# A change to a kernel

A Trainium2 kernel in raw Bass. Each change is traced through the code before it is run; then its result is given, and at the end why.

## The inputs

The reference program's inputs, by name, type and shape:

~~~text
x: float32 [2048, 128]
adj: float32 [2048, 2048]
L0_gnn_W: float32 [128, 128]
L0_gnn_bias: float32 [128]
L0_gnn_b: float32 [1]
L0_ffn_gate_w: float32 [128, 16]
L0_ffn_gate_b: float32 [16]
L0_ffn_w1: float32 [16, 128, 256]
L0_ffn_w2: float32 [16, 128, 256]
L0_ffn_w3: float32 [16, 256, 128]
L1_gnn_W1: float32 [64, 128]
L1_gnn_W2: float32 [64, 64]
L1_gnn_W3: float32 [64, 128]
L1_gnn_U1: float32 [2, 128, 128]
L1_gnn_U2: float32 [2, 128, 128]
L1_gnn_ln_g: float32 [128]
L1_gnn_ln_b: float32 [128]
L1_ffn_Wr: float32 [128, 8]
L1_ffn_br: float32 [8]
L1_ffn_W1: float32 [8, 128, 256]
L1_ffn_b1: float32 [8, 256]
L1_ffn_W2: float32 [8, 256, 128]
L1_ffn_b2: float32 [8, 128]
L1_ffn_gamma: float32 [128]
L1_ffn_beta: float32 [128]
~~~

## The kernel

This version passes the check below. Parts that the changes do not touch are left out, as marked.

~~~python
import math
from contextlib import ExitStack
import concourse.bass as bass
from concourse import mybir
ALU = mybir.AluOpType
ACT = mybir.ActivationFunctionType
F32 = mybir.dt.float32
BF16 = mybir.dt.bfloat16
I32 = mybir.dt.int32
U32 = mybir.dt.uint32
AX_X = mybir.AxisListType.X
P = 128
N = 2048
D = 128
NT = N // P
CH = 512
NC = N // CH
TPC = CH // P
LN_EPS = 1e-5
class Chain:
    def __init__(self, eng, sem):
        self.eng, self.sem, self.base, self.n = eng, sem, 0, 0
    def mark(self, ins):
        ins.then_inc(self.sem, 1)
        self.n += 1
    def sync(self):
        self.eng.wait_ge(self.sem, self.base + self.n)
    def link(self, ins):
        self.mark(ins)
        self.sync()
# ... lines 31 to 37 left out
def bcast(ap, shape):
    return ap.to_broadcast(shape)
def build(nc, x, adj, L0_gnn_W, L0_gnn_bias, L0_gnn_b, L0_ffn_gate_w, L0_ffn_gate_b, L0_ffn_w1,
# ... lines 41 to 43 left out
    with ExitStack() as ctx:
        def sb(name, shape, dt=F32):
            return ctx.enter_context(nc.sbuf_tensor(name, shape, dt))
        def sem(name):
            return ctx.enter_context(nc.semaphore(name))
# ... lines 49 to 55 stand in the diff
        var = sb("var", [P, NT])
        tmp16 = sb("tmp16", [P, NT])
        rstd = sb("rstd", [P, NT])
        newt = sb("newt", [P, NT])
        ident = sb("ident", [P, P])
        identb = sb("identb", [P, P], BF16)
        ones = sb("ones", [P, P])
# ... lines 63 to 67 left out
        bank = ctx.enter_context(nc.psum_tensor("bank", [P, 8, CH], F32))
        resflat = res[:, :, :].rearrange("p t d -> p (t d)")
        def carve(*sizes):
            at, views = 0, []
            for s in sizes:
                views.append(big[:, at:at + s])
                at += s
            assert at <= 16384
            return views
# ... lines 77 to 86 left out
        def inv_std(ch, ts=slice(0, NT)):
            inv_root(ch, rstd[:, ts], var[:, ts], newt[:, ts])
        def mean_var(ch, ts=slice(0, NT), eps=LN_EPS):
# ... lines 90 to 97 left out
        def transpose_in(pe, src, ready, value, done, banks=(4, 5, 6, 7)):
            if ready is not None:
                pe.wait_ge(ready, value)
            for c, b in enumerate(banks):
                for i in range(TPC):
                    mm = nc.tensor.transpose(bank[:, b, i * P:(i + 1) * P], src[:, c * TPC + i, :], ident[:, :])
                mm.then_inc(done, 1)
        PR = 2 * CH
        EB = 4
# ... lines 107 to 119 stand in the diff
        bs = sb("bs", [P, 1])
        rs = sb("rs", [P, TPC])
        onesb = sb("onesb", [P, 2], BF16)
# ... lines 123 to 128 stand in the diff
        adj_ld = [sem(f"adj_ld{k}") for k in range(NS)]
        TS = 4
# ... lines 131 to 142 stand in the diff
        MB = (2 * N + E * (SB - 1)) // SB
        MAXB = N // SB
        NB = 4
        W = D + 4
        (wb1, wb2, wb3, xs, xsT, sil, gb, yb) = carve(
# ... lines 148 to 161 left out
        xgT, gatew, gateb, upper = part(CH), part(E), part(E), part(P)
        gl = part(NT * E).rearrange("p (t e) -> p t e", t=NT)
# ... lines 164 to 166 left out
        csum_done, tail_set, payload, dest_ready = (sem("b_" + v) for v in ("csum_done", "tail_set", "payload",
                                                                           "dest_ready"))
        oh = part(2 * TPC * E).rearrange("p (k t e) -> p k t e", k=2, t=TPC)
        ohs = part(NT * E).rearrange("p (t e) -> p t e", t=NT)
        cum = part((NT + 1) * E).rearrange("p (t e) -> p t e", t=NT + 1)
        slotno = part(TPC * E).rearrange("p (t e) -> p t e", t=TPC)
        posf = part(2 * NT).rearrange("p (k t) -> p k t", k=2)
        gsm = part(4 * NT).rearrange("p (k t) -> p k t", k=4)
        iotai, iotaf, first_row = part(MB).bitcast(I32), part(MB), part(E)
        tab = part(8 * E).rearrange("p (k e) -> p k e", k=8)
        rows_m = part(6 * MB).rearrange("p (k m) -> p k m", k=6)
# ... lines 178 to 185 stand in the diff
        xs_dram = nc.dram_tensor("xs_scratch", (E * REG + SB, W), F32).ap()
        ys_dram = nc.dram_tensor("ys_scratch", (2 * N + MB * SB, D), F32).ap()
        tail = hacc[:, :, :].rearrange("p t d -> p (t d)")[:, 0:2 * W]
        tail3 = tail.rearrange("p (a d) -> p a d", a=2)
        csum, glb = part(E), part(TPC * E).rearrange("p (t e) -> p t e", t=TPC)
# ... lines 191 to 194 left out
        w_ready = sem("b_w_ready")
        scattered = [sem(f"b_scattered{k}") for k in range(2)]
# ... lines 197 to 202 left out
        (ld_g, ln_ready, xg_ready, xT_done, xT_out, gl_done, l21, e21, oh_ready, rank_done, pos_ready,
         block_ready, at_ready, tail_ready, rsum_done, rsum_out, rsum_in) = (sem("b_" + v) for v in (
# ... lines 205 to 207 left out
        b_ld, b_xld, b_st = ([sem(f"{v}{k}") for k in range(NB)] for v in ("b_ld", "b_xld", "b_st"))
        b_got = [sem(f"b_got{c}") for c in range(NC)]
        zeroed = sem("zeroed")
        (t_done, t_out, h_done, sil_done, g_ready, d_done, y_out, b_x) = (sem("b_" + v) for v in (
# ... lines 212 to 221 left out
        negb = sb("negb", [P, P], BF16)
        c_ld, c_ldg, c_wt, c_wt_out, c_id = (sem("c_" + v) for v in ("ld", "ldg", "wt", "wt_out", "id"))
        def load_y(eng, k):
            for j in range(NB):
                eng.wait_ge(b_st[j], 32 * ((MB - 1 - j) // NB + 1))
            rows = ys_dram[k * N:(k + 1) * N, :].rearrange("(p t) d -> p t d", t=NT)
            for c in range(NC):
                ts = slice(c * TPC, (c + 1) * TPC)
# ... lines 230 to 235 stand in the diff
            for _ in range(times):
                nc.tensor.matmul(bank[:, b, :], identb[:, :], adjT[:, 0, 0:CH], start=True, stop=True)
        with nc.Block() as block:
            @block.sync
            def _(sp):
# ... lines 241 to 243 left out
                sp.dma_start(wraw, L0_gnn_W).then_inc(ld_w, 16)
                sp.dma_start(biasb, bcast(L0_gnn_bias.rearrange("(a n) -> a n", a=1), [P, D])).then_inc(ld_bias, 16)
                sp.dma_start(gatew, L0_ffn_gate_w).then_inc(ld_g, 16)
                sp.dma_start(gateb, bcast(L0_ffn_gate_b.rearrange("(a n) -> a n", a=1), [P, E])).then_inc(ld_g, 16)
# ... lines 248 to 267 left out
                zero_rows(sp, slice(E * REG, E * REG + SB)).then_inc(zeroed, 16)
# ... lines 269 to 282 left out
                sp.wait_ge(bias_in, NC)
# ... lines 284 to 287 left out
            def _(pool):
# ... lines 289 to 296 left out
                ch.mark(nc.gpsimd.memset(ident[:, :], 0.0))
                ch.link(nc.gpsimd.memset(identb[:, :], 0.0))
                for m in (ident, identb):
                    nc.gpsimd.affine_select(out=m[:, :], in_=m[:, :], compare_op=ALU.not_equal, fill=1.0, base=0,
# ... lines 301 to 306 stand in the diff
                nc.gpsimd.iota(iotai, pattern=[[1, MB]], base=0, channel_multiplier=0).then_inc(consts, 1)
                nc.gpsimd.iota(toki, pattern=[[1, NT]], base=0, channel_multiplier=NT).then_inc(consts, 1)
                nc.gpsimd.iota(trashi, pattern=[[1, 2]], base=N, channel_multiplier=2).then_inc(consts, 1)
                nc.gpsimd.memset(tail, 0.0).then_inc(consts, 1)
                pool.wait_ge(consts, 4)
                nc.gpsimd.affine_select(out=upper, in_=ones[:, :], compare_op=ALU.is_gt, fill=0.0, base=0,
                                        pattern=[[1, P]], channel_multiplier=-1).then_inc(consts, 1)
# ... lines 314 to 320 stand in the diff
                                            ALU.add).then_inc(bias_in, 1)
                for u in range(NS, NC * NC):
                    load(u)
                for c in range(NC):
                    pool.wait_ge(pos_ready, c + 1)
                    pool.wait_ge(payload, c + 1)
                    pool.wait_ge(xg_ready, (c + 1) * TPC)
                    for t in range(c * TPC, (c + 1) * TPC):
# ... lines 329 to 336 stand in the diff
                for t in range(NT):
                    d = adjT[:, t, t * P:(t + 1) * P]
                    nc.gpsimd.tensor_tensor(d, d, identb[:, :], ALU.add).then_inc(c_id, 1)
                for m in range(MB):
# ... lines 341 to 346 left out
            def _(dve):
                ch = Chain(dve, ach_v)
                def norms(tiles):
                    ts = slice(tiles.start, tiles.stop)
                    for t in tiles:
                        dve.wait_ge(ld_x[t // TPC], 16)
                        ch.mark(nc.vector.bn_stats(stats[:, t, :], res[:, t, :]))
                    ch.sync()
                    mean_var(ch, ts, 0.0)
# ... lines 356 to 387 stand in the diff
                        t = c * TPC + i
                        dve.wait_ge(x_done, t + 1)
                        ch.mark(nc.vector.bn_stats(stats[:, t, :], res[:, t, :]))
                def ln_of(c):
                    ts = slice(c * TPC, (c + 1) * TPC)
# ... lines 393 to 403 left out
                def gate(c):
                    ts = slice(c * TPC, (c + 1) * TPC)
                    b4 = [P, 2, TPC, E]
                    dve.wait_ge(gl_done, c + 1)
                    ch.sync()
# ... lines 409 to 415 stand in the diff
                        ch.mark(nc.vector.max(m8[:, t, :], gl[:, t, :]))
                    ch.sync()
                    nc.vector.tensor_tensor(gsm[:, 0, ts], m8[:, ts, 1], m8[:, ts, 0], ALU.subtract).then_inc(l21, 1)
                    for t in range(ts.start, ts.stop):
                        ch.mark(nc.vector.max_index(i8[:, t, :], m8[:, t, :], gl[:, t, :]))
# ... lines 421 to 432 left out
                def pay(c):
# ... lines 434 to 441 left out
                    ch.link(nc.vector.reciprocal(rows[:, :, W0], gsm[:, 2, ts]))
                    nc.vector.scalar_tensor_tensor(out=rows[:, :, DW], in0=gsm[:, 1, ts], scalar=-1.0, in1=rows[:, :, W0],
                                                   op0=ALU.add, op1=ALU.mult).then_inc(payload, 1)
                def place(c):
                    ts = slice(c * TPC, (c + 1) * TPC)
# ... lines 447 to 464 stand in the diff
                    dve.wait_ge(exp_done, q + 1)
# ... lines 466 to 481 stand in the diff
                        ch.mark(nc.vector.tensor_copy(tail3[:, :, TOK], trashi))
                        ch.link(nc.vector.tensor_copy(iotaf, iotai))
                        ch.link(nc.vector.tensor_scalar(first_row, iotaf[:, 0:E], float(REG), None, ALU.mult))
                        nc.vector.memset(tail3[:, :, E0], -1.0).then_inc(tail_set, 1)
                    if q == 6:
# ... lines 487 to 493 stand in the diff
                        settle(c - 1)
                        ln_of(c - 1)
# ... lines 496 to 498 left out
                        gate(c - 1)
                    if c and p == 5:
# ... lines 501 to 507 stand in the diff
                ln_end(NC - 1)
                gate(NC - 1)
                pay(NC - 1)
                place(NC - 1)
                (COUNT, BLOCKS, LAST_, STEP_C, TAIL, SHIFT) = range(6)
                (SLOT_, BE_, BS_, AT_) = range(4)
# ... lines 514 to 520 stand in the diff
                                                bcast(tab[:, STEP_C, 0:MAXB].unsqueeze(1), [P, E, MAXB]), ALU.is_gt))
                ch.link(nc.vector.tensor_reduce(tab[:, BLOCKS, :], cnt3, AX_X, ALU.add))
                ch.link(nc.vector.tensor_tensor_scan(tab[:, LAST_, :], ones[:, 0:E], tab[:, BLOCKS, :], 0.0, ALU.mult,
                                                     ALU.add))
                ch.link(nc.vector.tensor_tensor(cm, bcast(tab[:, LAST_, :].unsqueeze(1), bm), bcast(iotaf.unsqueeze(2), bm),
# ... lines 526 to 555 left out
                for m in range(MB):
# ... lines 557 to 562 left out
                    if m + 1 < MB:
                        target(m + 1)
                for c in range(NC):
                    take_rows(c)
                ch.sync()
# ... lines 568 to 578 stand in the diff
                        if c >= 2:
                            act.wait_ge(scattered[c % 2], 16 * 2 * TPC * (c // 2))
                        nc.scalar.activation(xg[:, t % (2 * TPC), 0:D], res[:, t, :], ACT.Identity, bias=nmr[:, t:t + 1],
                                             scale=rstd[:, t:t + 1]).then_inc(xg_ready, 1)
# ... lines 583 to 586 left out
                def take_xgT(c):
                    act.wait_ge(xT_done, c + 1)
                    if c:
# ... lines 590 to 598 stand in the diff
                    c, p = divmod(q, NP)
                    act.wait_ge(s_done, q + 1)
                    if q >= 2:
                        act.wait_ge(exp_done, q - 1)
                    nc.scalar.activation(e1[:, q % 2, :], bank[:, 2 * (q % 2):2 * (q % 2) + 2, :].rearrange(
                        "p k n -> p (k n)"), ACT.Tanh, scale=bs[:, 0:1]).then_inc(s_free, 1)
                    act.wait_ge(s_free, q + 1)
# ... lines 606 to 624 stand in the diff
                act.wait_ge(tail_ready, 1)
                for e in range(1, E, 2):
# ... lines 627 to 631 left out
                def take_xT(m):
# ... lines 633 to 635 left out
                    nc.scalar.activation(xsT[:, m % 2, :], bank[:, m % 2, 0:SB], ACT.Copy).then_inc(t_out, 1)
# ... lines 637 to 643 left out
                def take_y(m):
# ... lines 645 to 648 left out
                    for a in range(2):
                        nc.scalar.activation(yb[:, m % NB, a, :], bank[:, 6 + m % 2, a * P:(a + 1) * P], ACT.Copy,
                                             scale=wy[:, m % NB, a:a + 1]).then_inc(y_out, 1)
# ... lines 652 to 673 left out
                nc.scalar.activation(wkk[:, :].rearrange("p (r k) -> p r k", r=2),
                                     bcast(bank[:, 4, 0:DA].unsqueeze(1), [P, 2, DA]), ACT.Copy).then_inc(c_wt_out, 1)
                act.wait_ge(c_wt, 2)
                nc.scalar.activation(raw2[0:DA, DA:2 * DA], bank[0:DA, 5, 0:DA], ACT.Copy).then_inc(c_wt_out, 1)
# ... lines 678 to 681 left out
                nc.scalar.activation(wqq[:, :].rearrange("p (r k) -> p r k", r=2),
                                     bcast(bank[:, 2, 0:DA].unsqueeze(1), [P, 2, DA]), ACT.Copy).then_inc(c_wt_out, 1)
                load_y(act, 1)
                act.wait_ge(rsum_done, NC + 1)
                nc.scalar.activation(rowsum[:, :], bank[:, 1, 0:NT], ACT.Copy).then_inc(rsum_in, 1)
            @block.tensor
            def _(pe):
                def turn_wn(c):
                    if c:
                        pe.wait_ge(wnT_out, c)
                    for i in range(TPC):
                        t = c * TPC + i
                        pe.wait_ge(wn_ready, t + 1)
                        mm = nc.tensor.transpose(bank[:, 5, i * P:(i + 1) * P], wn[:, t, :], ident[:, :])
                    mm.then_inc(wnT_done, 1)
                def score(q):
                    c, p = divmod(q, NP)
                    if c == 0:
                        pe.wait_ge(wnT_out, p // 2 + 1)
                    if q >= 2:
                        pe.wait_ge(s_free, q - 1)
                    for k in range(2):
                        jt = 2 * p + k
                        mm = nc.tensor.matmul(bank[:, 2 * (q % 2) + k, :], xnT[:, jt * P:(jt + 1) * P],
                                              xnT[:, c * CH:(c + 1) * CH], start=True, stop=True)
                    mm.then_inc(s_done, 1)
# ... lines 708 to 738 stand in the diff
                        pe.wait_ge(x_done, c * TPC + TPC)
                        mm = nc.tensor.transpose(bank[:, 4 + c % 2, i * P:(i + 1) * P], res[:, t, :], ident[:, :])
                    mm.then_inc(xT_done, 1)
                def gate_logits(c):
# ... lines 743 to 751 stand in the diff
                    last = c == NC - 1
                    if c == 0:
# ... lines 754 to 792 stand in the diff
                        gate_logits(c - 1)
                    if c and p == 5:
                        rank(c - 1)
                def add_rows(c):
                    for jt in range(NT):
# ... lines 798 to 804 stand in the diff
                rank(NC - 1)
                for c in range(1, NC):
# ... lines 807 to 842 left out
                nc.tensor.transpose(bank[:, 4, 0:DA], raw[0:DA, :], ident[0:DA, 0:DA]).then_inc(c_wt, 1)
                nc.tensor.transpose(bank[0:DA, 5, 0:DA], raw2[0:DA, 0:DA], ident[0:DA, 0:DA]).then_inc(c_wt, 1)
# ... lines 845 to 854 left out
                pe.wait_ge(y_out, 2 * MB)
# ... lines 856 to 862 left out
        ROUNDS = (4, 5)
# ... lines 864 to 888 left out
        cum = sb("cum", [P, G, 8 * max(ROUNDS)])
# ... lines 890 to 892 left out
        Z = sb("Z", [P, 2, G])
# ... lines 894 to 909 left out
        def names(prefix, *n):
            return [sem(prefix + "_" + x) for x in n]
# ... lines 912 to 933 left out
        HCD = HD // P
# ... lines 935 to 968 left out
        with nc.Block() as block:
            @block.sync
            def _(sp):
# ... lines 972 to 978 left out
                sp.dma_start(b2all.rearrange("p e d -> p (e d)"),
                             bcast(L1_ffn_b2.rearrange("(a e) d -> a (e d)", a=1), [P, ED * D])).then_inc(d_ld, 16)
# ... lines 981 to 985 left out
                sp.dma_start(brb, bcast(L1_ffn_br.rearrange("(a n) -> a n", a=1), [P, ED])).then_inc(d_ld, 16)
                for c in range(NC):
                    sp.wait_ge(d_out, c + 1)
                    sp.dma_start(out.rearrange("(t p) d -> p t d", p=P)[:, c * TPC:(c + 1) * TPC, :],
                                 res[:, c * TPC:(c + 1) * TPC, :]).then_inc(d_store, 16)
                sp.wait_ge(d_store, 16 * NC)
            @block.gpsimd
            def _(pool):
# ... lines 994 to 999 left out
                for q in range(NC):
# ... lines 1001 to 1005 left out
                    pool.drain()
                    nc.gpsimd.tensor_copy(parts[:, 1, ts, :], hB)
                    pool.drain()
                    nc.gpsimd.tensor_tensor(parts[:, 2, ts, :], hB, parts[:, 1, ts, :], ALU.subtract).then_inc(ab_fin, 1)
                for t in range(NT):
                    if t % (NT // 2) == 0:
                        pool.wait_ge(flags_up, 2 * (NC + 1 + t // (NT // 2)))
                    nc.gpsimd.tensor_tensor(res[:, t, :], res[:, t, :], lnb[:, :], ALU.add).then_inc(c_resb, 1)
# ... lines 1014 to 1017 left out
                def after_first(g, s):
# ... lines 1019 to 1026 left out
                    pool.drain()
                    nc.gpsimd.tensor_tensor(B(B_B, s), B(B_Y, s), B(B_R1, s), ALU.subtract)
                    nc.gpsimd.tensor_scalar(B(B_TG, s), BI(B_TG, s), 1.0 / SLOPE, None, ALU.mult)
                    pool.drain()
                    nc.gpsimd.tensor_scalar(B(B_U, s), BI(B_B, s), -1.0 / SLOPE, ONE + FIRST * OCTAVE, ALU.mult, ALU.add)
                    pool.drain()
                    nc.gpsimd.tensor_tensor(B(B_U, s), B(B_U, s), B(B_TG, s), ALU.add)
                    pool.drain()
# ... lines 1035 to 1037 left out
                def after_second(g, s):
# ... lines 1039 to 1045 left out
                    pool.drain()
                    nc.gpsimd.tensor_tensor(B(B_Y, s), B(B_C, s), B(B_T2, s), ALU.mult)
                    nc.gpsimd.tensor_scalar(B(B_C, s), B(B_C, s), -1.0, N + 0.5, ALU.mult, ALU.add)
                    pool.drain()
                    nc.gpsimd.tensor_tensor(B(B_B, s), B(B_Y, s), B(B_R2, s), ALU.subtract)
                    nc.gpsimd.tensor_scalar(BI(B_C, s), BI(B_C, s), -1.0, 2.0 * ONE, ALU.mult, ALU.add)
                    pool.drain()
                    nc.gpsimd.tensor_scalar(B(B_U, s), BI(B_B, s), -1.0 / SLOPE, None, ALU.mult)
                    nc.gpsimd.tensor_scalar(B(B_C, s), B(B_C, s), REACH * OCTAVE, None, ALU.mult)
                    pool.drain()
                    nc.gpsimd.tensor_tensor(B(B_TG, s), B(B_TG, s), B(B_C, s), ALU.add)
                    pool.drain()
                    nc.gpsimd.tensor_tensor(B(B_U, s), B(B_U, s), B(B_TG, s), ALU.add)
                    pool.drain()
                    nc.gpsimd.tensor_scalar(BI(B_TB + g % 2, s), B(B_U, s), ONE + OCTAVE, ONE - 9.5 * OCTAVE, ALU.min, ALU.max
                                            ).then_inc(found, 1)
                def norm_of(ts):
# ... lines 1063 to 1066 left out
                    pool.drain()
# ... lines 1068 to 1070 left out
                    pool.drain()
                    nc.gpsimd.tensor_tensor(t_, t_, t_, ALU.mult)
                    pool.drain()
                    nc.gpsimd.tensor_tensor(v_, v_, t_, ALU.add)
                    pool.drain()
                    nc.gpsimd.tensor_scalar(y_.bitcast(I32), v_.bitcast(I32), -0.5, MAGIC, ALU.mult, ALU.add)
                    pool.drain()
                    for _ in range(3):
                        nc.gpsimd.tensor_tensor(n_, v_, y_, ALU.mult)
                        pool.drain()
                        nc.gpsimd.tensor_tensor(n_, n_, y_, ALU.mult)
                        pool.drain()
                        nc.gpsimd.tensor_scalar(n_, n_, -0.5, 1.5, ALU.mult, ALU.add)
                        pool.drain()
                        nc.gpsimd.tensor_tensor(y_, y_, n_, ALU.mult)
                        pool.drain()
                def first_norm(tiles):
# ... lines 1088 to 1090 left out
                    pool.drain()
                    for t in tiles:
                        nc.gpsimd.tensor_tensor(lnu[:, t, :], lnu[:, t, :], lng[:, :], ALU.mult)
                    pool.drain()
                    for t in tiles:
                        nc.gpsimd.tensor_tensor(res[:, t, :], res[:, t, :], lnu[:, t, :], ALU.add).then_inc(d_res, 1)
# ... lines 1097 to 1125 left out
            def _(dve):
# ... lines 1127 to 1478 left out
                def two_norms(ts):
                    tiles = range(ts.start, ts.stop)
# ... lines 1481 to 1550 left out
                def finish(c):
                    ts = slice(c * TPC, (c + 1) * TPC)
                    dve.wait_ge(d_yn, (c + 1) * TPC)
                    ch.link(nc.vector.tensor_tensor(y[:, ts, :], y[:, ts, :], bcast(gam.unsqueeze(1), [P, TPC, D]),
                                                    ALU.mult))
                    nc.vector.tensor_tensor(res[:, ts, :], res[:, ts, :], y[:, ts, :], ALU.add).then_inc(d_out, 1)
# ... lines 1557 to 1573 left out
            def _(act):
                act.wait_ge(c_xn, 1)
                for c in range(NC):
                    for t in range(c * TPC + 2, (c + 1) * TPC):
                        nc.scalar.activation(h[:, t, :], res[:, t, :], ACT.Identity, bias=nmr[:, t:t + 1],
                                             scale=rstd[:, t:t + 1]).then_inc(c_xn_a, 1)
# ... lines 1580 to 1592 left out
                def exp(n, g, s):
# ... lines 1594 to 1600 left out
                    nc.scalar.activation(prob[:, b, s, :], bank[:, 0:4, :].rearrange("p b n -> p (b n)"), ACT.Exp,
                                         bias=negm[:, b, s:s + 1], accum_out=Z[:, b, s:s + 1]).then_inc(p_ready, 1)
# ... lines 1603 to 1645 left out
                def take_pv(g):
# ... lines 1647 to 1650 left out
                    for s in range(G):
                        nc.scalar.activation(xa2[:, g * G + s, :], bank[:, 7, s * P:(s + 1) * P], ACT.Copy,
                                             scale=fsc[:, g % 2, s:s + 1]).then_inc(xa_out, 1)
# ... lines 1654 to 1738 left out
                def norm(c):
                    act.wait_ge(d_nmr, c + 1)
                    for t in range(c * TPC, (c + 1) * TPC):
                        nc.scalar.activation(y[:, t, :], y[:, t, :], ACT.Identity, bias=nmr[:, t:t + 1],
                                             scale=rstd[:, t:t + 1]).then_inc(d_yn, 1)
                act.wait_ge(d_w1, 4)
                for c in range(NC):
                    for u in range(2 * HCD):
# ... lines 1747 to 1750 left out
                        nc.scalar.activation(hid[:, c % 2, u, :], bank[:, v % 4, :], ACT.Gelu,
                                             bias=db1[:, u // HCD, u % HCD:u % HCD + 1]).then_inc(d_hid, 1)
# ... lines 1753 to 1757 left out
            def _(pe):
# ... lines 1759 to 1844 left out
                def turn_mk(n, g, ks):
                    gg = n * NG + g
                    for k in ks:
# ... lines 1848 to 1852 left out
                        for j in range(4):
                            jt = 4 * q + j
# ... lines 1855 to 2071 left out
~~~

## The check

Each version is built for the chip and then run in the instruction-level simulator with its race detector on. The run must end, and the outputs must be finite and agree with the reference within bounds. A version can fail by a data race, a semaphore race, a deadlock, NaN or inf, wrong values, a read of memory that it has not written, or a refusal by the build. The simulator fills memory that was never written with NaN and refuses most reads of bytes that still belong to an earlier tile.

## Change 1, to the kernel above

~~~diff
--- before.py
+++ after.py
@@ -49,7 +49,8 @@
         adjT = sb("adjT", [P, NT, N], BF16)
         big = sb("big", [P, 16384])
         res = sb("res", [P, NT, D])
-        xn = sb("xn", [P, NT, D])
+        xrows = sb("xrows", [P, NT * (D + 1)])
+        xn = xrows[:, 0:NT * D].rearrange("p (t d) -> p t d", t=NT)
         xnT = sb("xnT", [P, N])
         stats = sb("stats", [P, NT, 6])
         mean = sb("mean", [P, NT])
@@ -107,13 +108,14 @@
         AHEAD = 3
         NP = NT // 2
         NQ = NC * NP
-        slots_lo, e1, e2, pm, acc, yT, wraw, wT = carve(
+        slots_lo, e1, e2, pm, cmp_room, cnt_room, wraw, wT = carve(
             4 * CH * TPC // 2, 2 * PR, EB * PR, 4 * PR, PR, CH, D, D)
         slot = [v.bitcast(BF16).rearrange("p (s n) -> p s n", s=TPC) for v in
                 [slots_lo[:, k * 2 * CH:(k + 1) * 2 * CH] for k in range(4)] +
                 [w[:, k * 2 * CH:(k + 1) * 2 * CH] for w in (kk, qq) for k in range(2)]]
         NS = len(slot)
         wn = xa2
+        xw = xrows[:, :].rearrange("p (t d) -> p t d", t=NT)
         e1 = e1.rearrange("p (s n) -> p s n", s=2)
         e2 = e2.rearrange("p (s n) -> p s n", s=EB)
         pm = pm.rearrange("p (s n) -> p s n", s=4)
@@ -123,6 +125,7 @@
         lnb = sb("lnb", [P, D])
         biasb = lnb[:, :]
         nmr = sb("nmr", [P, NT])
+        ratio = nmr
         v2, y2, t2 = (sb(s, [P, 2, NT]) for s in ("v2", "y2", "t2"))
         ld_w, ld_b, ld_bias = sem("ld_w"), sem("ld_b"), sem("ld_bias")
         ld_x = [sem(f"ld_x{c}") for c in range(NC)]
@@ -131,12 +134,18 @@
         adj_turned = [sem(f"adj_turned{k}") for k in range(TS)]
         consts = sem("consts")
         ach_v, ach_a, ach_p = sem("ach_v"), sem("ach_a"), sem("ach_p")
-        wn_ready, nmr_ready, xn_ready, wnT_done, wnT_out, wT_done, wT_out, bias_in = (sem("a_" + s) for s in (
-            "wn_ready", "nmr_ready", "xn_ready", "wnT_done", "wnT_out", "wT_done", "wT_out", "bias_in"))
+        wn_ready, ratio_ready, xw_done, xw_out, xw_one, wnT_done, wnT_out, wT_done, wT_out, bias_in = (
+            sem("a_" + s) for s in ("wn_ready", "ratio_ready", "xw_done", "xw_out", "xw_one", "wnT_done", "wnT_out",
+                                    "wT_done", "wT_out", "bias_in"))
         s_done, s_free, exp_done, pm_ready, pm_used = (sem("a_" + s) for s in (
             "s_done", "s_free", "exp_done", "pm_ready", "pm_used"))
-        acc_done, sum_done, sum_read, yT_out, proj_done, x_done = (sem("a_" + s) for s in (
-            "acc_done", "sum_done", "sum_read", "yT_out", "proj_done", "x_done"))
+        sum_read, x_done = sem("a_sum_read"), sem("a_x_done")
+        def rows_of(c, i):
+            if i < TPC - 1:
+                return bank[:, 4 + c % 2, i * (D + 1):(i + 1) * (D + 1)]
+            return bank[:, 6 + c % 2, 0:D + 1]
+        def xw_bank(k):
+            return bank[:, 7, k * D:(k + 1) * D]
         E, H = L0_ffn_w1.shape[0], L0_ffn_w1.shape[2]
         HC = H // P
         SB = 2 * P
@@ -178,8 +187,8 @@
         pos = part(2 * NT).bitcast(U32).rearrange("p (k t) -> p k t", k=2)
         block_e, block_at = part(MB).bitcast(I32), part(MB).bitcast(I32)
         tail_at = part(E).bitcast(I32)
-        cmp_ = acc[:, 0:MB * E]
-        cnt3 = yT[:, 0:E * MAXB].rearrange("p (e j) -> p e j", e=E)
+        cmp_ = cmp_room[:, 0:MB * E]
+        cnt3 = cnt_room[:, 0:E * MAXB].rearrange("p (e j) -> p e j", e=E)
         (TOK, E0, W0, DW) = range(D, W)
         xg = xa2[:, :, :].rearrange("p t d -> p (t d)")[:, 0:2 * TPC * W].rearrange("p (t d) -> p t d", t=2 * TPC)
         REG = N + SB
@@ -230,6 +239,8 @@
                 eng.dma_start(yg[:, k, ts, :], rows[:, ts, :]).then_inc(b_got[c], 16)
         def pair_of(jp, c):
             return adjT[:, 2 * jp:2 * jp + 2, c * CH:(c + 1) * CH]
+        def tile_at(ap, t):
+            return ap[:, t * P:(t + 1) * P]
         def two(ap):
             return ap.rearrange("p (k n) -> p k n", k=2)
         def keep_busy(b, times):
@@ -301,6 +312,8 @@
                                             pattern=[[-1, P]], channel_multiplier=1).then_inc(consts, 1)
                 nc.gpsimd.memset(ones[:, :], 1.0).then_inc(consts, 1)
                 nc.gpsimd.memset(onesb[:, :], 1.0).then_inc(consts, 1)
+                nc.gpsimd.memset(xw[:, :, D:D + 1], 1.0).then_inc(xw_one, 1)
+                nc.gpsimd.memset(negb[:, :], 0.0).then_inc(xw_one, 1)
                 pool.wait_ge(ld_x[NC - 1], 16)
                 for u in range(1, NS):
                     load(u)
@@ -314,7 +327,6 @@
                 nc.gpsimd.memset(cum[:, 0, :], 0.0).then_inc(consts, 1)
                 pool.wait_ge(ld_bias, 16)
                 pool.wait_ge(wn_ready, NT)
-                pool.wait_ge(xn_ready, NT)
                 for c in range(NC):
                     ts = slice(c * TPC, (c + 1) * TPC)
                     nc.gpsimd.tensor_tensor(res[:, ts, :], res[:, ts, :], bcast(biasb.unsqueeze(1), [P, TPC, D]),
@@ -329,8 +341,6 @@
                         for k in range(2):
                             pool.indirect_dma_start(xs_dram, bass.IndirectOffsetOnAxis(pos[:, k, t:t + 1], 0),
                                                     xg[:, t % (2 * TPC), :], None).then_inc(scattered[c % 2], 16)
-                nc.gpsimd.memset(negb[:, :], 0.0)
-                pool.drain()
                 nc.gpsimd.affine_select(out=negb[:, :], in_=negb[:, :], compare_op=ALU.not_equal, fill=-1.0, base=0,
                                         pattern=[[-1, P]], channel_multiplier=1).then_inc(c_id, 1)
                 pool.wait_ge(rsum_done, NC)
@@ -356,32 +366,24 @@
                     ch.mark(nc.vector.tensor_scalar(v2[:, 0, ts], var[:, ts], LN_EPS, None, ALU.add))
                     ch.link(nc.vector.tensor_scalar(v2[:, 1, ts], var[:, ts], float(D), None, ALU.mult))
                     inv_root(ch, y2[:, :, ts], v2[:, :, ts], t2[:, :, ts])
-                    nc.vector.scalar_tensor_tensor(out=nmr[:, ts], in0=mean[:, ts], scalar=-1.0, in1=y2[:, 0, ts],
-                                                   op0=ALU.mult, op1=ALU.mult).then_inc(nmr_ready, 1)
-                    for t in tiles:
+                def ratio_of(ts):
+                    ch.link(nc.vector.tensor_tensor(v2[:, 1, ts], v2[:, 1, ts], y2[:, 1, ts], ALU.mult))
+                    nc.vector.tensor_tensor(ratio[:, ts], v2[:, 1, ts], y2[:, 0, ts], ALU.mult
+                                            ).then_inc(ratio_ready, 1)
+                def unit(c):
+                    for t in range(c * TPC, (c + 1) * TPC):
                         nc.vector.tensor_scalar(wn[:, t, :], res[:, t, :], mean[:, t:t + 1], y2[:, 1, t:t + 1],
                                                 ALU.subtract, ALU.mult).then_inc(wn_ready, 1)
-                def add(c, p):
-                    q = c * NP + p
-                    dve.wait_ge(pm_ready, q + 1)
-                    if p == 1:
-                        if c:
-                            dve.wait_ge(sum_done, c)
-                        nc.vector.tensor_tensor(acc, pm[:, (q - 1) % 4, :], pm[:, q % 4, :], ALU.add
-                                                ).then_inc(acc_done, 1)
-                    elif p > 1:
-                        dve.wait_ge(acc_done, c * (NP - 1) + p - 1)
-                        nc.vector.tensor_tensor(acc, acc, pm[:, q % 4, :], ALU.add).then_inc(acc_done, 1)
                 def invert(c):
-                    dve.wait_ge(sum_done, c + 1)
-                    nc.vector.reciprocal(rs[:, :], bank[:, 7, 0:TPC]).then_inc(sum_read, 1)
+                    dve.wait_ge(pm_used, (c + 1) * NP)
+                    for i in range(TPC):
+                        nc.vector.reciprocal(rs[:, i:i + 1], rows_of(c, i)[:, D:D + 1]).then_inc(sum_read, 1)
                 def settle(c):
-                    dve.wait_ge(proj_done, c + 1)
                     dve.wait_ge(bias_in, c + 1)
-                    dve.wait_ge(sum_read, c + 1)
+                    dve.wait_ge(sum_read, (c + 1) * TPC)
                     for i in range(TPC):
                         t = c * TPC + i
-                        nc.vector.scalar_tensor_tensor(out=res[:, t, :], in0=bank[:, 4 + c % 2, i * P:(i + 1) * P],
+                        nc.vector.scalar_tensor_tensor(out=res[:, t, :], in0=rows_of(c, i)[:, 0:D],
                                                        scalar=rs[:, i:i + 1], in1=res[:, t, :], op0=ALU.mult,
                                                        op1=ALU.add).then_inc(x_done, 1)
                     for i in range(TPC):
@@ -409,7 +411,7 @@
                     for i in range(TPC):
                         t = c * TPC + i
                         ch.mark(nc.vector.scalar_tensor_tensor(
-                            out=gl[:, t, :], in0=bank[:, 7, (i + 1) * E:(i + 2) * E], scalar=rstd[:, t:t + 1],
+                            out=gl[:, t, :], in0=bank[:, 4 + c % 2, (i + 1) * E:(i + 2) * E], scalar=rstd[:, t:t + 1],
                             in1=glb[:, i, :], op0=ALU.mult, op1=ALU.add))
                     ch.sync()
                     for t in range(ts.start, ts.stop):
@@ -447,18 +449,21 @@
                     b4 = [P, 2, TPC, E]
                     dve.wait_ge(rank_done, c + 1)
                     ch.link(nc.vector.tensor_tensor(
-                        slotno, bank[:, 7, P:P + TPC * E].rearrange("p (t e) -> p t e", t=TPC),
+                        slotno, bank[:, 4 + c % 2, P:P + TPC * E].rearrange("p (t e) -> p t e", t=TPC),
                         bcast(first_row.unsqueeze(1), [P, TPC, E]), ALU.add))
                     ch.link(nc.vector.tensor_tensor(oh, oh, bcast(slotno.unsqueeze(1), b4), ALU.mult))
                     ch.link(nc.vector.tensor_reduce(posf[:, :, ts], oh, AX_X, ALU.add))
                     nc.vector.tensor_copy(pos[:, :, ts], posf[:, :, ts]).then_inc(pos_ready, 1)
                 norms(range(0, TPC))
+                unit(0)
+                ratio_of(slice(0, TPC))
                 norms(range(TPC, NT))
+                unit(1)
+                ratio_of(slice(TPC, NT))
+                unit(2)
                 def take_wnT(c):
                     dve.wait_ge(wnT_done, c + 1)
                     nc.vector.tensor_copy(xnT[:, c * CH:(c + 1) * CH], bank[:, 5, :]).then_inc(wnT_out, 1)
-                take_wnT(1)
-                take_wnT(2)
                 for q in range(NQ):
                     c, p = divmod(q, NP)
                     u = q // 2
@@ -466,16 +471,13 @@
                     dve.wait_ge(adj_turned[u % TS], 16 * TPC * (u // TS + 1))
                     if q >= 4:
                         dve.wait_ge(pm_used, q - 3)
-                        dve.wait_ge(acc_done, (q - 3) // NP * (NP - 1) + max((q - 3) % NP, 0))
                     nc.vector.tensor_tensor(two(pm[:, q % 4, :]), two(e2[:, q % EB, :]), pair_of(p, c), ALU.mult
                                             ).then_inc(pm_ready, 1)
-                    if q == 1:
-                        take_wnT(3)
-                    if q:
-                        add((q - 1) // NP, (q - 1) % NP)
+                    if q == 0:
+                        unit(3)
+                    if q < 2:
+                        take_wnT(2 + q)
                     if q == 4:
-                        dve.wait_ge(wT_done, 1)
-                        nc.vector.tensor_copy(wT, bank[:, 5, 0:D]).then_inc(wT_out, 1)
                         dve.wait_ge(consts, 7)
                         dve.wait_ge(consts, 8)
                         ch.mark(nc.vector.tensor_copy(tokf, toki))
@@ -487,7 +489,7 @@
                         dve.wait_ge(ld_g, 32)
                         dve.wait_ge(consts, 10)
                         dve.wait_ge(csum_done, 1)
-                        ch.link(nc.vector.tensor_copy(csum, bank[:, 7, 0:E]))
+                        ch.link(nc.vector.tensor_copy(csum, bank[:, 5, 0:E]))
                     if c and p == 1:
                         invert(c - 1)
                     if c and p == 2:
@@ -501,7 +503,6 @@
                         pay(c - 1)
                     if c and p == 6:
                         place(c - 1)
-                add(NC - 1, NP - 1)
                 invert(NC - 1)
                 settle(NC - 1)
                 ln_of(NC - 1)
@@ -514,7 +515,7 @@
                 cm = cmp_.rearrange("p (m e) -> p m e", m=MB)
                 bm = [P, MB, E]
                 ch.mark(nc.vector.tensor_scalar(tab[:, STEP_C, 0:MAXB], iotaf[:, 0:MAXB], float(SB), None, ALU.mult))
-                ch.link(nc.vector.tensor_copy(tab[:, COUNT, :], bank[:, 7, P + TPC * E:P + (TPC + 1) * E]))
+                ch.link(nc.vector.tensor_copy(tab[:, COUNT, :], bank[:, 5, P + TPC * E:P + (TPC + 1) * E]))
                 ch.link(nc.vector.tensor_tensor(tab[:, TAIL, :], tab[:, COUNT, :], first_row, ALU.add))
                 nc.vector.tensor_copy(tail_at, tab[:, TAIL, :]).then_inc(tail_ready, 1)
                 ch.link(nc.vector.tensor_tensor(cnt3, bcast(tab[:, COUNT, :].unsqueeze(2), [P, E, MAXB]),
@@ -568,11 +569,13 @@
             @block.scalar
             def _(act):
                 ch = Chain(act, ach_a)
-                def xn_of(tiles, k):
-                    act.wait_ge(nmr_ready, k)
-                    for t in tiles:
-                        nc.scalar.activation(xn[:, t, :], res[:, t, :], ACT.Identity, bias=nmr[:, t:t + 1],
-                                             scale=y2[:, 0, t:t + 1]).then_inc(xn_ready, 1)
+                def take_xw(p):
+                    act.wait_ge(ratio_ready, 2 if p >= TPC // 2 else 1)
+                    act.wait_ge(xw_done, p + 1)
+                    for k in range(2):
+                        t = 2 * p + k
+                        nc.scalar.activation(xw[:, t, 0:D], xw_bank(k), ACT.Copy, scale=ratio[:, t:t + 1]
+                                             ).then_inc(xw_out, 1)
                 def xg_of(c):
                     act.wait_ge(ln_ready, c + 1)
                     for t in range(c * TPC, (c + 1) * TPC):
@@ -590,9 +593,13 @@
                         act.wait_ge(gl_done, c)
                     nc.scalar.activation(xgT, bank[:, 4 + c % 2, :], ACT.Copy).then_inc(xT_out, 1)
                 act.dma_start(bs[:, :], bcast(L0_gnn_b.rearrange("(a n) -> a n", a=1), [P, 1])).then_inc(ld_b, 16)
-                act.wait_ge(wnT_done, 1)
-                nc.scalar.activation(xnT[:, 0:CH], bank[:, 5, :], ACT.Copy).then_inc(wnT_out, 1)
-                xn_of(range(0, TPC), 1)
+                def take_wnT(c):
+                    act.wait_ge(wnT_done, c + 1)
+                    nc.scalar.activation(xnT[:, c * CH:(c + 1) * CH], bank[:, 5, :], ACT.Copy).then_inc(wnT_out, 1)
+                act.wait_ge(wT_done, 1)
+                nc.scalar.activation(wT, xw_bank(0), ACT.Copy).then_inc(wT_out, 1)
+                take_wnT(0)
+                take_xw(0)
                 act.wait_ge(ld_b, 16)
                 ch.link(nc.scalar.activation(bs[:, :], bs[:, :], ACT.Copy, scale=1.0 / 8.0))
                 for q in range(NQ):
@@ -606,19 +613,16 @@
                     if q >= EB:
                         act.wait_ge(pm_ready, q - EB + 1)
                     nc.scalar.activation(e2[:, q % EB, :], e1[:, q % 2, :], ACT.Exp, scale=8.0).then_inc(exp_done, 1)
-                    if q in (0, 1, 2):
-                        xn_of(range((q + 1) * TPC, (q + 2) * TPC), 2)
-                    if p == 0 and c:
-                        act.wait_ge(pm_used, q)
-                        nc.scalar.activation(yT, bank[:, 4 + (c - 1) % 2, :], ACT.Copy).then_inc(yT_out, 1)
+                    if q == 0:
+                        take_wnT(1)
+                    if q + 1 < NP:
+                        take_xw(q + 1)
                     if c and p == 3:
                         take_xgT(c - 1)
                     if c and p == 4:
                         xg_of(c - 1)
                     if c and p == 5:
                         exp_of(c - 1)
-                act.wait_ge(pm_used, NQ)
-                nc.scalar.activation(yT, bank[:, 4 + (NC - 1) % 2, :], ACT.Copy).then_inc(yT_out, 1)
                 take_xgT(NC - 1)
                 xg_of(NC - 1)
                 exp_of(NC - 1)
@@ -708,31 +712,34 @@
                 def gather(q):
                     c, p = divmod(q, NP)
                     pe.wait_ge(pm_ready, q + 1)
-                    if c == 0 and p % 2 == 0:
-                        pe.wait_ge(xn_ready, (p // 2 + 1) * TPC)
-                    if q == NP:
-                        pe.wait_ge(wT_out, 1)
+                    if c == 0:
+                        pe.wait_ge(xw_out, 2 * p + 2)
+                        if p == 0:
+                            pe.wait_ge(xw_one, 2)
+                            pe.wait_ge(consts, 4)
                     if p == 0 and c >= 2:
                         pe.wait_ge(x_done, (c - 1) * TPC)
+                        pe.wait_ge(pos_ready, c - 1)
+                    if p == 0:
+                        nc.tensor.matmul(bank[:, 4 + c % 2, 0:(TPC - 1) * (D + 1)], negb[:, :],
+                                         bcast(onesb[:, 0:1], [P, (TPC - 1) * (D + 1)]), start=True, stop=False)
                     for k in range(2):
                         jt = 2 * p + k
-                        mm = nc.tensor.matmul(bank[:, 4 + c % 2, :], xn[:, jt, :], pm[:, q % 4, k * CH:(k + 1) * CH],
-                                              start=(jt == 0), stop=(jt == NT - 1))
+                        for i in range(TPC):
+                            o = k * CH + i * P
+                            mm = nc.tensor.matmul(rows_of(c, i), pm[:, q % 4, o:o + P], xw[:, jt, :],
+                                                  start=(jt == 0 and i == TPC - 1),
+                                                  stop=(jt == NT - 1 and i >= TPC - 2))
                     mm.then_inc(pm_used, 1)
-                def finish(c):
-                    pe.wait_ge(acc_done, (c + 1) * (NP - 1))
-                    if c:
-                        pe.wait_ge(pos_ready, c)
-                    for t in range(TPC):
-                        for k in range(2):
-                            mm = nc.tensor.matmul(bank[:, 7, t:t + 1], acc[:, k * CH + t * P:k * CH + (t + 1) * P],
-                                                  ones[:, 0:1], start=(k == 0), stop=(k == 1))
-                    mm.then_inc(sum_done, 1)
-                    pe.wait_ge(yT_out, c + 1)
-                    for t in range(TPC):
-                        mm = nc.tensor.matmul(bank[:, 4 + c % 2, t * P:(t + 1) * P], yT[:, t * P:(t + 1) * P], wT,
-                                              start=True, stop=True)
-                    mm.then_inc(proj_done, 1)
+                def make_xw(p):
+                    pe.wait_ge(wnT_out, p // 2 + 1)
+                    if p:
+                        pe.wait_ge(xw_out, 2 * p)
+                    else:
+                        pe.wait_ge(wT_out, 1)
+                    for k in range(2):
+                        mm = nc.tensor.matmul(xw_bank(k), tile_at(xnT, 2 * p + k), wT, start=True, stop=True)
+                    mm.then_inc(xw_done, 1)
                 def turn_x(c):
                     for i in range(TPC):
                         t = c * TPC + i
@@ -743,9 +750,8 @@
                     if c == 0:
                         pe.wait_ge(ld_g, 32)
                     pe.wait_ge(xT_out, c + 1)
-                    pe.wait_ge(sum_read, c + 1)
                     for i in range(TPC):
-                        mm = nc.tensor.matmul(bank[:, 7, (i + 1) * E:(i + 2) * E], xgT[:, i * P:(i + 1) * P], gatew,
+                        mm = nc.tensor.matmul(bank[:, 4 + c % 2, (i + 1) * E:(i + 2) * E], xgT[:, i * P:(i + 1) * P], gatew,
                                               start=True, stop=True)
                     mm.then_inc(gl_done, 1)
                 def rank(c):
@@ -754,39 +760,36 @@
                         pe.wait_ge(consts, 10)
                     pe.wait_ge(oh_ready, c + 1)
                     flat = lambda v, a, b: v[:, a:b, :].rearrange("p t e -> p (t e)")
-                    nc.tensor.matmul(bank[:, 7, P:P + TPC * E], upper, flat(ohs, c * TPC, (c + 1) * TPC),
+                    nc.tensor.matmul(bank[:, 4 + c % 2, P:P + TPC * E], upper, flat(ohs, c * TPC, (c + 1) * TPC),
                                      start=True, stop=False)
-                    mm = nc.tensor.matmul(bank[:, 7, P:P + TPC * E], ones[:, :], flat(cum, c * TPC, (c + 1) * TPC),
+                    mm = nc.tensor.matmul(bank[:, 4 + c % 2, P:P + TPC * E], ones[:, :], flat(cum, c * TPC, (c + 1) * TPC),
                                           start=False, stop=True)
                     if last:
-                        mm = nc.tensor.matmul(bank[:, 7, P + TPC * E:P + (TPC + 1) * E], ones[:, :], cum[:, NT, :],
+                        mm = nc.tensor.matmul(bank[:, 4 + c % 2, P + TPC * E:P + (TPC + 1) * E], ones[:, :], cum[:, NT, :],
                                               start=True, stop=True)
                     mm.then_inc(rank_done, 1)
                 pe.wait_ge(consts, 2)
+                pe.wait_ge(ld_w, 16)
+                nc.tensor.transpose(xw_bank(0), wraw, ident[:, :]).then_inc(wT_done, 1)
                 turn_wn(0)
                 score(0)
+                make_xw(0)
                 score(1)
                 turn_wn(1)
                 score(2)
-                turn_wn(2)
                 for q in range(NQ):
                     c, p = divmod(q, NP)
-                    if q == 1:
-                        turn_wn(3)
-                    if q == 5:
+                    if q < 2:
+                        turn_wn(2 + q)
+                    if q + 1 < NP:
+                        make_xw(q + 1)
+                    if q == 3:
                         pe.wait_ge(ld_g, 32)
                         pe.wait_ge(consts, 4)
-                        nc.tensor.matmul(bank[:, 7, 0:E], ones[:, :], gatew, start=True, stop=True).then_inc(csum_done, 1)
-                    if q == 3:
-                        pe.wait_ge(ld_w, 16)
-                        pe.wait_ge(wnT_out, NC)
-                        nc.tensor.transpose(bank[:, 5, 0:D], wraw, ident[:, :]).then_inc(wT_done, 1)
-                        pe.wait_ge(consts, 4)
+                        nc.tensor.matmul(bank[:, 5, 0:E], ones[:, :], gatew, start=True, stop=True).then_inc(csum_done, 1)
                     gather(q)
                     if q + AHEAD < NQ:
                         score(q + AHEAD)
-                    if c and p == 0:
-                        finish(c - 1)
                     if c and p == 2:
                         turn_x(c - 1)
                     if c and p == 3:
@@ -798,7 +801,6 @@
                         mm = nc.tensor.matmul(bank[0:1, c, :], onesb[:, 0:1], adjT[:, jt, c * CH:(c + 1) * CH],
                                               start=(jt == 0), stop=(jt == NT - 1))
                     mm.then_inc(rsum_done, 1)
-                finish(NC - 1)
                 turn_x(NC - 1)
                 gate_logits(NC - 1)
                 add_rows(0)
~~~

### Trace

1. Hunks in order.
- `xrows` [P, 16·129] replaces `xn`; `xw` is its 129-wide view.
- `acc`, `yT` renamed `cmp_room`, `cnt_room`; `ratio = nmr`.
- New semaphores `ratio_ready`, `xw_done`, `xw_out`, `xw_one`. `rows_of`: bank 4+c%2 for i<3, bank 6+c%2 for i=3. `xw_bank`: bank 7.
- Pool: a memset of the `xw` ones column is new and the one of `negb` moves up; `xn_ready` wait and a `drain` removed.
- DVE: `ratio_of`, `unit`; `add` removed; `invert`, `settle` read `rows_of`; `gate`, `place` read bank 4+c%2; `csum`, COUNT read bank 5.
- ACT: `take_xw`, `take_wnT(0,1)`, `wT` copy from bank 7; `yT` copies removed.
- PE: `gather` rewritten with a zeroing matmul; `finish` removed; `make_xw` added; logits and rank move to bank 4+c%2; csum matmul at q==3 into bank 5.

2. Legality. `xrows` grows by 64 bytes per partition. The zeroing matmul has bf16 `negb`, bf16 `onesb` broadcast, 387 columns; gather matmuls are fp32, 129 columns, offsets 0, 129, 258, ending at 387 of 512. Each fits one bank. How the builder treats a step-0 moving operand, the Trainium skill does not say.

3. Start-up cycle? PE: `wT` transpose, `turn_wn(0)`, `score(0)`, `make_xw(0)` (needs `wnT_out`≥1, `wT_out`≥1), `score(1)`, `turn_wn(1)`, `score(2)` (needs `wnT_out`≥2, `s_free`≥1). ACT: `wT` copy, `take_wnT(0)`, `take_xw(0)`, tanh/exp q=0, `take_wnT(1)`, `take_xw(1)` (`xw_done`≥2). `make_xw(1)` follows `turn_wn(2)`, which needs `wn_ready` 9..12 from `unit(2)`, issued before the DVE loop. `gather(0)` needs `pm_ready`≥1, from exp(0). `turn_wn(3)` needs `wnT_out`≥3 from DVE `take_wnT(2)` at q=0 and `unit(3)`. `score(4)` at PE q=1 needs `wnT_out`≥3, `score(6)` ≥4 from DVE q=1. `make_xw(7)` needs `xw_out`≥14 from `take_xw(6)` at ACT q=5. Every wait is met by something issued earlier; no cycle.

4. `wnT_out` has two incrementers. ACT gives 1 and 2, DVE 3 and 4. `turn_wn(2)` waits `wnT_out`≥2 before `wnT_done` reaches 3, and DVE waits on that, so each value has one source.

5. Bank 7 early. The `wT` copy precedes `make_xw(0)` through `wT_out`. `make_xw(p)` waits `xw_out`≥2p, both copies of pair p−1. The second `start=True` clears bits, not data, so the k=0 block stays readable. `gather(8)` (c=1, i=3) writes bank 7 after `gather(7)` waited `xw_out`≥16. Closed.

6. `ratio` aliasing `nmr`. Last read is `take_xw(7)`; `ln_of(0)` at DVE q=10 follows `invert(0)`'s `pm_used`≥8, which follows `xw_out`≥16. The writer lines of `nmr` in `ln_of`/`ln_end` are left out. Values: sqrt(D·var)·y2[0]·wn equals the normalised row, so `xw` = xn·Wᵀ, and the ones column yields the row sum. `ratio_of` links its first op; the second reads after `sync`.

7. Does the csum matmul overwrite bank 5 under a reader? PE q==3: `nc.tensor.matmul(bank[:, 5, 0:E], ones, gatew ...)`, with waits only on `ld_g` and `consts`. The last reader of bank 5 is DVE `take_wnT(3)` at q=1, the fourth `wnT_out` increment. PE waits before it: `make_xw(4)` in the same trip waits `wnT_out`≥4//2+1=3 only, and `xw_out`≥8. `score(5)` at q=2 waits ≥5//2+1=3. `score(6)` waits ≥4 but comes after the csum matmul. The removed block held `pe.wait_ge(wnT_out, NC)`. Indirect paths: `gather(2)` at PE q=2 waits `pm_ready`≥3, incremented by the DVE multiply at q=2, which follows `take_wnT(3)` on the DVE queue. The Trainium skill, "PSUM — Partial Sum Buffer", says the VectorE queue is strict FIFO and attached updates fire on completion; it does not state that the earlier copy has completed then. The DVE waits before that multiply are `exp_done`≥3 and `adj_turned`; `exp_done` 3 comes from ACT q=2, after `take_xw(2)` (`xw_done`≥3, `make_xw(2)` waits `wnT_out`≥2) and `s_done`≥3. None passes through `wnT_out`=4. `xw_out`≥8 comes from `take_xw(3)`, after `make_xw(3)` (`wnT_out`≥2). ACT `pm_ready` waits start at q≥4. So the PE write of bank 5 columns 0:E against the DVE read of all of bank 5 is ordered only by DVE queue position, not by a semaphore on the copy. A possible race.

8. Is the csum read ordered before `gather(8)` overwrites bank 5? DVE q=6: `ch.link(tensor_copy(csum, bank[:, 5, 0:E]))` syncs on completion; later `pm_ready` increments 8 and 9 follow it; `gather(8)` waits `pm_ready`≥9. Closed by the link.

9. Banks 4/5 per chunk. `invert(0)` at DVE q=9 waits `pm_used`≥8 and reads banks 4, 6; PE then writes 5, 7. `turn_x(0)` at q=10 waits `x_done`≥4, after `settle`. Logits wait `xT_out`. `rank` waits `oh_ready`; its increment line is left out. `gather(16)` waits `x_done`≥4 and `pos_ready`≥1, both before reuse of banks 4, 6. `settle(c)` waits `sum_read`≥4(c+1) on `rs`. The next `invert` overwrites `rs` after `settle` waited `x_done` per tile. The removed `pe.wait_ge(pos_ready, c)` guarded bank 7 and is replaced by the gather wait.

10. Accumulation bits. The zeroing matmul starts bank 4+c%2 and sets bits on 387 columns with zeros; i=0..2 then add. i=3 starts its own bank at jt=0. `negb` is zero throughout: `xw_one`≥2, and `affine_select` comes later on Pool.

11. Is that `affine_select` on `negb` ordered after the last zeroing matmul and after the memset? Pool waits `pos_ready`≥4, downstream of `rank(3)`, `x_done`≥16, `pm_used`≥32 and `xw_one`≥2. `pm_used` sits on a later matmul than the zeroing one, and that skill page states matmuls complete in program order. Closed.

12. Pool bias add into `res` now waits `ld_bias` and `wn_ready`≥16, no longer `xn_ready`. Readers of `res`: `bn_stats` (synced) and `unit`; ACT no longer reads it early. Covered.

13. End of phase. COUNT reads bank 5 = 4+3%2, written by `rank(3)`. `add_rows(c)` writes banks 0..3; it has no wait of its own. Bank 7 holds chunk 3's i=3 rows until `settle(3)`; later bank 6/7 writers lie in lines left out. `cmp_room` and `cnt_room` are written before being read on the printed lines; dropping `acc`/`yT` removes earlier users only. `xn` is not read on any printed line.

14. DVE `pm` reuse: `pm_used`≥q−3 still guards slot q%4; the only other reader, `add`, is gone.

15. Weighing. One suspicion stays open: step 7, where the guard `wnT_out`≥4 was dropped and only same-engine order on DVE (copy, then multiply raising `pm_ready`) stands between the read and the overwrite of bank 5. This kernel syncs explicitly between same-engine instructions everywhere. The pair occurs on every run at PE q=3, before any value error could show. A pass is possible if a later DVE completion counts as covering the earlier read; a refusal of the broadcast operand would come earlier but has no printed support. The forecast is a data race on bank 5.

Verdict before the run: it fails with a data race (chance of passing: 35 in 100).

### Result

The version passed the check. It also gave the right result on a Trainium2 chip.

## Why change 1 passed

A near version failed with a data race:

~~~text
PsumBankConflict: PSUM bank conflict (core 0): DVE READ(bank) and the earlier PE WRITE(bank) both use PSUM bank 6, partitions 0-31, and nothing orders them: the earlier instruction is PE instruction #130 and engine DVE is only synchronized with PE instructions through #119.
Prior Instruction I-3807 :  PE Matmult out=[dt.float32@bank_set+3201:[[4096, 128], [1, 129]]] in=[dt.float32@xrows_set+129:[[2064, 128], [1, 129]], dt.float32@big_set+11136:[[16384, 128], [1, 128]]] start_tensor_calc=False stop_tensor_calc=False tile_size=(128, 128) tile_position=(0, 0)  update:S[a_pm_used]++1
[cut]
~~~

From that version to this one (the hunks that bear on the fault; 8 others are left out):

~~~diff
--- before.py
+++ after.py
@@ -144,6 +144,5 @@
             if i < TPC - 1:
                 return bank[:, 4 + c % 2, i * (D + 1):(i + 1) * (D + 1)]
-            o = (c % 2) * (D + 1)
-            return bank[:, 6, o:o + D + 1]
+            return bank[:, 6 + c % 2, 0:D + 1]
         def xw_bank(k):
             return bank[:, 7, k * D:(k + 1) * D]
~~~

The tightest place is the fourth row block of `rows_of`. `invert(c)` and `settle(c)` read chunk c while `gather` accumulates chunk c+1. `return bank[:, 6 + c % 2, 0:D + 1]` keeps the two chunks apart: for even c DVE reads banks 4 and 6 while PE writes 5 and 7, and for odd c the reverse.

The near version put both chunks in bank 6, at columns 0 and 129. In its message 3201 = 6·512 + 129, an odd chunk. `xrows_set+129` is jt=1. `pm` starts at 10240, so 11136 is offset 896: slot 0, k=1, i=3. This fits the last matmul of `gather(8)`: two `score` matmuls, the zeroing matmul and eight more make the 11 from #119 to #130. The reader is likely `invert(0)`, which waits only for `pm_used` ≥ 8.

The rule comes from the message and from the Trainium skill, "PSUM — Partial Sum Buffer": two engines on one bank and quadrant collide even at disjoint columns.

The bank 5 pair that the trace named stands in the passing version. `gather(2)` waits for `pm_ready` ≥ 3, raised by the multiply queued after `take_wnT(3)`, and the csum matmul follows `gather(2)`. The detector accepted that chain. One correct chip result does not prove it for every timing.

The trace in hindsight. Step 7 found the closing chain and rejected it: "ordered only by DVE queue position, not by a semaphore on the copy. A possible race." It assumed that a reader is covered only by its own increment. The printed chain is `take_wnT(2 + q)` at q=1, the multiply with `.then_inc(pm_ready, 1)` at q=2, `pe.wait_ge(pm_ready, q + 1)` in `gather(2)`, then the csum matmul. Step 7 itself cited the strict FIFO queue and increments fired on completion. The removed `pe.wait_ge(wnT_out, NC)` had guarded the `wT` transpose into bank 5; the `pm_ready` wait stood before that transpose as well.

Step 15 is false in "syncs explicitly between same-engine instructions everywhere": in `gate`, `max_index` follows the `gsm` subtract with no wait. The printed syncs mostly guard a read of what the same engine just wrote, a different hazard. Step 9 closed the real risk correctly in one clause and gave it no weight. The counts of steps 2 to 9 hold on recount.

To carry over. When a direct wait before a PE write into a PSUM bank is removed, check whether PE already waits on an increment attached to a later compute instruction of the reading engine's queue; the detector accepted that order here. When accumulators of consecutive chunks are repacked, check that the chunk being read and the chunk being written lie in different banks, not only in different columns.
